# A change to a kernel

A Trainium2 kernel in raw Bass for eight cores. Each change is traced through the code before it is run; then its result is given, and at the end why.

## The inputs

From the reference program:

~~~python
kernel_name = 'mk_recurrent_d1_jaxref_4096_8803b8'
def setup_inputs(seed: int = 0):
    np.random.seed(seed)
    _w = jnp.asarray
    def _L0_attn_setup():
        import jax, jax.numpy as jnp
        import numpy as np
        EMBED = 4096
        H = 32
        KV = 8
        D = EMBED // H
        REP = H // KV
        def _rope(t, cos, sin):
            t = t.reshape(*t.shape[:-1], 2, D // 2)
            t1, t2 = (t[..., 0, :], t[..., 1, :])
            return jnp.concatenate([t1 * cos - t2 * sin, t1 * sin + t2 * cos], axis=-1)
        key = jax.random.key(seed)
        ks = jax.random.split(key, 7)
        B, S = (1, 2048)
        x = jax.random.normal(ks[0], (B, S, EMBED), dtype=jnp.float32)
        wq = jax.random.normal(ks[1], (EMBED, EMBED), dtype=jnp.float32) * 0.02
        bq = jax.random.normal(ks[2], (EMBED,), dtype=jnp.float32) * 0.02
        wk = jax.random.normal(ks[3], (EMBED, KV * D), dtype=jnp.float32) * 0.02
        bk = jax.random.normal(ks[4], (KV * D,), dtype=jnp.float32) * 0.02
        wv = jax.random.normal(ks[5], (EMBED, KV * D), dtype=jnp.float32) * 0.02
        bv = jax.random.normal(ks[6], (KV * D,), dtype=jnp.float32) * 0.02
        return {'x': x, 'wq': wq, 'bq': bq, 'wk': wk, 'bk': bk, 'wv': wv, 'bv': bv}
    _L0_attn_in = _L0_attn_setup()
    def _L0_ffn_setup():
        import jax, jax.numpy as jnp
        import numpy as np
        def sparsemax(z):
            E = z.shape[-1]
            z_sorted = -jnp.sort(-z, axis=-1)
            z_cum = jnp.cumsum(z_sorted, axis=-1)
            k = jnp.arange(1, E + 1, dtype=z.dtype)
            support = 1.0 + k * z_sorted > z_cum
            k_z = jnp.sum(support, axis=-1, keepdims=True)
            tau_sum = jnp.take_along_axis(z_cum, k_z.astype(jnp.int32) - 1, axis=-1)
            tau = (tau_sum - 1.0) / k_z.astype(z.dtype)
            return jnp.maximum(z - tau, 0.0)
        key = jax.random.key(seed)
        ks = jax.random.split(key, 6)
        B, S, D_IN, D_OUT, E, R = (8, 2048, 4096, 4096, 8, 16)
        x = jax.random.normal(ks[0], (B, S, D_IN), dtype=jnp.float32)
        W_base = jax.random.normal(ks[1], (D_OUT, D_IN), dtype=jnp.float32) * D_IN ** (-0.5)
        b_base = jax.random.normal(ks[2], (D_OUT,), dtype=jnp.float32) * 0.01
        W_router = jax.random.normal(ks[3], (E, D_IN), dtype=jnp.float32) * D_IN ** (-0.5)
        b_router = jnp.zeros((E,), dtype=jnp.float32)
        lora_A = jax.random.normal(ks[4], (E, D_IN, R), dtype=jnp.float32) * D_IN ** (-0.5)
        lora_B = jnp.zeros((E, R, D_OUT), dtype=jnp.float32)
        return {'x': x, 'W_base': W_base, 'b_base': b_base, 'W_router': W_router, 'b_router': b_router, 'lora_A': lora_A, 'lora_B': lora_B}
    _L0_ffn_in = _L0_ffn_setup()
    _d = {
        "L0_attn_x": _L0_attn_in["x"],
        "L0_attn_wq": _L0_attn_in["wq"],
        "L0_attn_bq": _L0_attn_in["bq"],
        "L0_attn_wk": _L0_attn_in["wk"],
        "L0_attn_bk": _L0_attn_in["bk"],
        "L0_attn_wv": _L0_attn_in["wv"],
        "L0_attn_bv": _L0_attn_in["bv"],
        "L0_ffn_W_base": _L0_ffn_in["W_base"],
        "L0_ffn_b_base": _L0_ffn_in["b_base"],
        "L0_ffn_W_router": _L0_ffn_in["W_router"],
        "L0_ffn_b_router": _L0_ffn_in["b_router"],
        "L0_ffn_lora_A": _L0_ffn_in["lora_A"],
        "L0_ffn_lora_B": _L0_ffn_in["lora_B"],
    }
    _x0 = _d["L0_attn_x"]
    _d["L0_attn_x"] = jax.random.normal(jax.random.fold_in(jax.random.key(seed), 1), (4, 2048, 4096), dtype=_x0.dtype)
    del _x0
    return _d
~~~

## The kernel

This version passes the check below.

~~~python
import numpy as np
from contextlib import ExitStack
import concourse.bass as bass
import concourse.mybir as mybir
from concourse.bass_utils import run_bass_kernel_spmd
F32 = mybir.dt.float32
BF16 = mybir.dt.bfloat16
AF = mybir.ActivationFunctionType
ALU = mybir.AluOpType
AX = mybir.AxisListType.X
DM = 4096
SEQ = 2048
NH = 16
NKV = 4
NT = 16
RSC = 0.08838834764831843
GUARD = (1.02 * RSC) ** 2
PRO = 64
FILLS = [("K", 0, b) for b in range(4)] + [("Q", 0, b) for b in range(4)]
for _h in range(NH):
    FILLS += [("G", _h, b) for b in range(4)]
    if _h % 4 == 1 and _h // 4 < 3:
        FILLS += [("K", _h // 4 + 1, b) for b in range(4)]
    if _h < NH - 1:
        FILLS += [("Q", _h + 1, b) for b in range(4)]
NMM = {"K": 32, "Q": 32, "G": 33}
COST = {"K": 1, "Q": 1, "G": 1}
def plan():
    steps = [[] for _ in range(PRO + 64 * NH)]
    done = [0] * len(FILLS)
    def spread(which, at):
        total = sum(NMM[FILLS[f][0]] * COST[FILLS[f][0]] for f in which)
        spent, k, j = 0, 0, 0
        for i, st in enumerate(at):
            while k < len(which) and spent * len(at) < total * (i + 1):
                f = which[k]
                kind = FILLS[f][0]
                need = (total * (i + 1) - spent * len(at) + COST[kind] * len(at) - 1) // (COST[kind] * len(at))
                n = min(NMM[kind] - j, max(1, need))
                steps[st].append((f, j, j + n))
                spent += n * COST[kind]
                j += n
                if j == NMM[kind]:
                    done[f] = st
                    k, j = k + 1, 0
    spread(list(range(8)), list(range(PRO)))
    f0 = 8
    for h in range(NH):
        n = 4 + (4 if h % 4 == 1 and h // 4 < 3 else 0) + (4 if h < NH - 1 else 0)
        base = PRO + 64 * h
        if h < NH - 1:
            spread(list(range(f0, f0 + n)), list(range(base, base + 64)))
        else:
            for b in range(4):
                spread([f0 + b], list(range(base + (0, 10, 24, 38)[b], base + (10, 24, 38, 52)[b])))
        f0 += n
    return steps, done
STEPS, DONE = plan()
ROPES = [f for f in range(len(FILLS)) if FILLS[f][0] != "G"]
GATES = [f for f in range(len(FILLS)) if FILLS[f][0] == "G"]
ROPE_OF = {f: i for i, f in enumerate(ROPES)}
GATE_OF = {(FILLS[f][1], FILLS[f][2]): i for i, f in enumerate(GATES)}
ROPE_Q = {(FILLS[f][1], FILLS[f][2]): i for i, f in enumerate(ROPES) if FILLS[f][0] == "Q"}
def at_step(fills, later, first=0):
    out = {}
    for i, f in enumerate(fills):
        out.setdefault(DONE[f] + later + (first if DONE[f] < PRO else 0), []).append(i)
    return out
ROPE_EV, ROPE_DO, ROPE_SQ = at_step(ROPES, 1), at_step(ROPES, 2), at_step(ROPES, 5)
ROPE_PT, ROPE_NM, ROPE_MX = at_step(ROPES, 6), at_step(ROPES, 8, 4), at_step(ROPES, 9, 4)
GATE_U, GATE_T, GATE_Y = at_step(GATES, 1), at_step(GATES, 3), at_step(GATES, 4)
LAST = PRO + 64 * NH + 10
BLOCKS = [FILLS[f][:2] for f in range(0, len(FILLS), 4)]
NB = len(BLOCKS)
BLOCK_AT = {}
for _w in range(2, NB):
    BLOCK_AT.setdefault(DONE[4 * (_w - 2) + 3] + 1, []).append(_w)
def av_steps(n):
    i = n % 16
    if n == 64 * NH:
        return [n - 3, n - 2, n - 1]
    if i == 0:
        return [n - 3, n - 2, n - 1] if n else []
    return [n - 3] if i >= 3 else []
def build_nc():
    nc = bass.Bass("TRN2", target_bir_lowering=False)
    xb = nc.dram_tensor("xb", [SEQ, DM], F32, kind="ExternalInput").ap()
    xr = nc.dram_tensor("xr", [64, 128, 512], F32, kind="ExternalInput").ap()
    wvp = nc.dram_tensor("wvp", [128, 32 * 512], F32, kind="ExternalInput").ap()
    law = nc.dram_tensor("law", [128, 32 * 136], F32, kind="ExternalInput").ap()
    wblk = nc.dram_tensor("wblk", [NB, 128, 33 * 128], F32, kind="ExternalInput").ap()
    bq2 = nc.dram_tensor("bq2", [128, NH], F32, kind="ExternalInput").ap()
    bk2 = nc.dram_tensor("bk2", [128, NKV], F32, kind="ExternalInput").ap()
    bb2 = nc.dram_tensor("bb2", [128, NH], F32, kind="ExternalInput").ap()
    bvr = nc.dram_tensor("bvr", [1, 512], F32, kind="ExternalInput").ap()
    brr = nc.dram_tensor("brr", [1, 8], F32, kind="ExternalInput").ap()
    cosf = nc.dram_tensor("cosf", [128, SEQ], F32, kind="ExternalInput").ap()
    ssin = nc.dram_tensor("ssin", [128, SEQ], F32, kind="ExternalInput").ap()
    i128 = nc.dram_tensor("i128", [128, 128], F32, kind="ExternalInput").ap()
    m32 = nc.dram_tensor("m32", [128, 128], F32, kind="ExternalInput").ap()
    out = nc.dram_tensor("out", [64, 128, 512], F32, kind="ExternalOutput").ap()
    es = ExitStack()
    SB = lambda n, sh, d: es.enter_context(nc.sbuf_tensor(n, sh, d))
    with es:
        xnt = SB("xnt", [128, 4 * 32 * 512], BF16)
        vt = SB("vt", [128, 16 * 4 * 130], BF16)
        ar = SB("ar", [128, 32000], BF16)
        c_id = SB("c_id", [128, 128], BF16)
        c_m32 = SB("c_m32", [128, 128], BF16)
        c_bq = SB("c_bq", [128, NH], F32)
        c_bk = SB("c_bk", [128, NKV], F32)
        c_bb = SB("c_bb", [128, NH], F32)
        c_br = SB("c_br", [128, 8], F32)
        c_eps = SB("c_eps", [128, 1], F32)
        c_scr = SB("c_scr", [128, 1], F32)
        kmx = SB("kmx", [128, 4], F32)
        part = SB("part", [128, 32], BF16)
        nmx = SB("nmx", [128, 2], F32)
        kmax2 = SB("kmax2", [128, 2], F32)
        qmx = SB("qmx", [128, 8], F32)
        bnd2 = SB("bnd2", [128, 8], F32)
        c_half = SB("c_half", [128, 1], F32)
        root = SB("root", [128, 8], F32)
        cneg = SB("cneg", [128, 8], F32)
        rz = SB("rz", [128, 4], F32)
        bank = [es.enter_context(nc.psum_tensor(f"pb{i}", [128, 512], F32)) for i in range(8)]
        xn4 = xnt[:].rearrange("p (tb fc c) -> p tb fc c", tb=4, c=512)
        vt4 = vt[:].rearrange("p (t k c) -> p t k c", t=16, c=130)
        def b16(o, n):
            return ar[:, o // 2:o // 2 + n]
        def f32(o, n):
            return ar[:, o // 2:o // 2 + 2 * n].bitcast(F32)
        wslot = [b16(0, 4224), b16(8448, 4224)]
        c_cos, c_sin = b16(16896, 2048), b16(20992, 2048)
        qch = [b16(25088 + 1024 * i, 512) for i in range(5)]
        qraw, qsw = b16(30208, 512), b16(31232, 512)
        exps = [b16(32256 + 1024 * i, 512) for i in range(4)]
        ych = [b16(36352 + 1024 * i, 512) for i in range(4)]
        turned, wide, wideT = b16(44544, 512), f32(45568, 32), f32(45696, 32)
        ubuf, tbuf, prod = f32(40448, 512), f32(42496, 512), f32(44544, 512)
        xo = [f32(46592, 512), f32(48640, 512)]
        yfeat = b16(50688, 512)
        hwT = b16(51712, 2048)
        kt = [b16(55808, 2048), b16(59904, 2048)]
        wv4 = b16(0, 16384).rearrange("p (k fc c) -> p k fc c", k=4, c=128)
        xs = [b16(32768, 4096), b16(40960, 4096), b16(51712, 4096)]
        bvrow = f32(49152, 512)
        law3 = b16(32768, 4352).rearrange("p (fc c) -> p fc c", c=136)
        bst = f32(60416, 48)
        mv = f32(60608, 2)
        sdv, rsd, nmr = f32(60616, 1), f32(60620, 1), f32(60624, 1)
        htok = b16(59904, 2048)
        zl, rv, mf = f32(41984, 128), f32(42496, 128), f32(43008, 128)
        tau, sr, cnt, rc = f32(43520, 16), f32(43584, 16), f32(43648, 16), f32(43712, 16)
        z3, rv3, mf3 = (a.rearrange("p (t c) -> p t c", c=8) for a in (zl, rv, mf))
        sem = lambda n: es.enter_context(nc.semaphore(n))
        s_cst, s_id, s_m32, s_law, s_cs = sem("s_cst"), sem("s_id"), sem("s_m32"), sem("s_law"), sem("s_cs")
        s_x = [sem("s_x0"), sem("s_x1"), sem("s_x2")]
        s_wv = [sem(f"s_wv{i}") for i in range(4)]
        s_w = [sem("s_w0"), sem("s_w1")]
        s_xl = [sem("s_xl0"), sem("s_xl1")]
        s_out = [sem("s_out0"), sem("s_out1")]
        s_yt = sem("s_yt")
        s_tr, s_v, s_lg, s_fill, s_s, s_av = sem("s_tr"), sem("s_v"), sem("s_lg"), sem("s_fill"), sem("s_s"), sem("s_av")
        s_prt = sem("s_prt")
        s_nrm, s_htr = sem("s_nrm"), sem("s_htr")
        s_fev = [sem("s_fev0"), sem("s_fev1")]
        s_sd, s_tev, s_exp, s_sq, s_t, s_hwT = sem("s_sd"), sem("s_tev"), sem("s_exp"), sem("s_sq"), sem("s_t"), sem("s_hwT")
        s_ini, s_var, s_xn, s_vadd, s_lev, s_hw = sem("s_ini"), sem("s_var"), sem("s_xn"), sem("s_vadd"), sem("s_lev"), sem("s_hw")
        s_rope, s_nmax, s_bq, s_y, s_avf, s_res = sem("s_rope"), sem("s_nmax"), sem("s_bq"), sem("s_y"), sem("s_avf"), sem("s_res")
        s_root, s_bnd = sem("s_root"), sem("s_bnd")
        block = es.enter_context(nc.Block())
        @block.gpsimd
        def _(e):
            def x_load(t):
                e.dma_start(out=xs[t % 3], in_=xb[128 * t:128 * t + 128, :]).then_inc(s_x[t % 3], 16)
            def wv_load(k):
                e.dma_start(out=wv4[:, k, :, :].rearrange("p fc c -> p (fc c)"),
                            in_=wvp[:, 4096 * k:4096 * k + 4096]).then_inc(s_wv[k], 16)
            x_load(0)
            e.dma_start(out=c_id[:], in_=i128).then_inc(s_id, 16)
            e.dma_start(out=c_m32[:], in_=m32).then_inc(s_m32, 16)
            x_load(1)
            wv_load(0)
            x_load(2)
            wv_load(1)
            for t in range(3, NT):
                e.wait_ge(s_tr, 4 * (t - 2))
                x_load(t)
                if t < 5:
                    wv_load(t - 1)
            e.wait_ge(s_tr, 4 * NT)
            e.dma_start(out=law3.rearrange("p fc c -> p (fc c)"), in_=law).then_inc(s_law, 16)
            e.wait_ge(s_v, NT)
            e.dma_start(out=wslot[0], in_=wblk[0]).then_inc(s_w[0], 16)
            e.dma_start(out=c_cos, in_=cosf).then_inc(s_cs, 16)
            e.dma_start(out=c_sin, in_=ssin).then_inc(s_cs, 16)
            e.dma_start(out=wslot[1], in_=wblk[1]).then_inc(s_w[1], 16)
            for st in range(LAST):
                for r in ROPE_MX.get(st, ()):
                    kind, h, b = FILLS[ROPES[r]]
                    if kind == "Q":
                        u = 4 * h + b
                        e.wait_ge(s_bq, u + 1)
                        e.tensor_tensor(root[:, u % 8:u % 8 + 1], bnd2[:, u % 8:u % 8 + 1], c_half[:],
                                        ALU.pow).then_inc(s_root, 1)
                        e.wait_ge(s_root, u + 1)
                        e.tensor_scalar(cneg[:, u % 8:u % 8 + 1], root[:, u % 8:u % 8 + 1], -1.0, None,
                                        ALU.mult).then_inc(s_bnd, 1)
                for w in BLOCK_AT.get(st, ()):
                    e.wait_ge(s_fill, 4 * (w - 2) + 4)
                    e.dma_start(out=wslot[w % 2], in_=wblk[w]).then_inc(s_w[w % 2], 16)
        @block.sync
        def _(e):
            e.dma_start(out=c_bq[:], in_=bq2).then_inc(s_cst, 16)
            e.dma_start(out=c_bk[:], in_=bk2).then_inc(s_cst, 16)
            e.dma_start(out=c_bb[:], in_=bb2).then_inc(s_cst, 16)
            e.dma_start(out=c_br[:], in_=brr.partition_broadcast(128)).then_inc(s_cst, 16)
            e.dma_start(out=bvrow, in_=bvr.partition_broadcast(128)).then_inc(s_cst, 16)
            e.wait_ge(s_vadd, NT)
            for u in range(2):
                e.dma_start(out=xo[u], in_=xr[u]).then_inc(s_xl[u], 16)
            for st in range(LAST):
                n = st - PRO
                for g in GATE_Y.get(st, ()):
                    e.wait_ge(s_y, g + 1)
                    if g >= 1:
                        e.wait_ge(s_yt, 16 * g)
                    if g >= 4:
                        e.wait_ge(s_avf, g - 3)
                    e.dma_start_transpose(out=ych[g % 4].rearrange("p (t c) -> p t c", c=128), in_=yfeat).then_inc(s_yt, 16)
                if n % 16 == 1 and 1 < n <= 64 * NH + 1:
                    u = n // 16 - 1
                    e.wait_ge(s_res, u + 1)
                    e.dma_start(out=out[u], in_=xo[u % 2]).then_inc(s_out[u % 2], 16)
                    if u + 2 < 64:
                        e.wait_ge(s_out[u % 2], 16 * (u // 2 + 1))
                        e.dma_start(out=xo[u % 2], in_=xr[u + 2]).then_inc(s_xl[u % 2], 16)
            e.wait_ge(s_out[0], 16 * 32)
            e.wait_ge(s_out[1], 16 * 32)
        @block.vector
        def _(e):
            e.memset(vt4[:, :, :, 128:130], 2.0)
            e.memset(c_half[:], 0.5)
            e.memset(c_eps[:], 1e-5).then_inc(s_ini, 1)
            def vadd(t):
                e.wait_ge(s_v, t + 1)
                if t == 0:
                    e.wait_ge(s_cst, 80)
                e.tensor_tensor(vt4[:, t, :, 0:128], bank[4 + t % 4][:].rearrange("p (k c) -> p k c", c=128),
                                bvrow.rearrange("p (k c) -> p k c", c=128), ALU.add).then_inc(s_vadd, 1)
            for t in range(NT):
                x = xs[t % 3]
                e.wait_ge(s_x[t % 3], 16 * (t // 3 + 1))
                for i in range(8):
                    e.bn_stats(bst[:, 6 * i:6 * i + 6], x[:, 512 * i:512 * i + 512])
                e.drain()
                e.bn_aggr(mv, bst).then_inc(s_var, 1)
                e.wait_ge(s_sd, t + 1)
                e.reciprocal(rsd, sdv)
                e.drain()
                e.tensor_scalar(nmr, mv[:, 0:1], rsd, -1.0, ALU.mult, ALU.mult)
                e.drain()
                e.tensor_scalar(x, x, rsd, nmr, ALU.mult, ALU.add).then_inc(s_xn, 1)
                if t == 4:
                    vadd(0)
                if t == 5:
                    vadd(1)
                    vadd(2)
                if t >= 5:
                    vadd(t - 2)
            vadd(NT - 2)
            vadd(NT - 1)
            for t in range(NT):
                e.wait_ge(s_lg, t + 1)
                e.tensor_tensor(z3[:, t, :], bank[t % 2][:, 128:136], c_br[:], ALU.add)
                e.tensor_copy(htok[:, 128 * t:128 * t + 128], bank[t % 2][:, 0:128]).then_inc(s_lev, 1)
            tau_b = tau.unsqueeze(2).to_broadcast([128, 16, 8])
            def sparse_first():
                e.drain()
                e.reduce_sum(tau, z3, axis=AX)
                e.drain()
                e.tensor_scalar(tau, tau, -1.0, 0.125, ALU.add, ALU.mult)
            def sparse_turn():
                e.drain()
                e.tensor_tensor(rv3, z3, tau_b, ALU.subtract)
                e.drain()
                e.tensor_scalar(rv, rv, 0.0, None, ALU.max)
                e.drain()
                e.tensor_scalar(mf, rv, 1e30, 1.0, ALU.mult, ALU.min)
                e.reduce_sum(sr, rv3, axis=AX)
                e.drain()
                e.reduce_sum(cnt, mf3, axis=AX)
                e.drain()
                e.reciprocal(rc, cnt)
                e.drain()
                e.scalar_tensor_tensor(out=sr, in0=sr, scalar=-1.0, in1=rc, op0=ALU.add, op1=ALU.mult)
                e.drain()
                e.tensor_tensor(tau, tau, sr, ALU.add)
            def sparse_end():
                e.drain()
                e.tensor_tensor(rv3, z3, tau_b, ALU.subtract)
                e.drain()
                e.tensor_scalar(rv, rv, 0.0, None, ALU.max)
                e.drain()
                h3 = htok.rearrange("p (g c) -> p g c", c=16)
                e.tensor_tensor(h3, h3, rv.unsqueeze(2).to_broadcast([128, 128, 16]), ALU.mult).then_inc(s_hw, 1)
            def finish(u):
                h, b = u // 4, u % 4
                e.wait_ge(s_av, 16 * (u + 1))
                e.wait_ge(s_yt, 16 * (GATE_OF[(h, b)] + 1))
                e.wait_ge(s_xl[u % 2], 16 * (u // 2 + 1))
                for k in range(2):
                    zc = bank[3 + k][:].rearrange("p (i c) -> p i c", c=256)[:, :, 128]
                    e.reciprocal(rz[:, 2 * k:2 * k + 2], zc)
                e.drain()
                if u >= 1:
                    e.wait_ge(s_res, u)
                for i in range(4):
                    mm = e.scalar_tensor_tensor(out=prod[:, 128 * i:128 * i + 128],
                                                in0=bank[3 + i // 2][:, 256 * (i % 2):256 * (i % 2) + 128],
                                                scalar=rz[:, i:i + 1], in1=ych[b][:, 128 * i:128 * i + 128],
                                                op0=ALU.mult, op1=ALU.mult)
                mm.then_inc(s_avf, 1)
                e.drain()
                e.tensor_tensor(xo[u % 2], prod, xo[u % 2], ALU.add).then_inc(s_res, 1)
            def rope(r):
                f = ROPES[r]
                kind, h, b = FILLS[f]
                e.wait_ge(s_fev[f % 2], f // 2 + 1)
                if r == 0:
                    e.wait_ge(s_cs, 32)
                if r >= 1:
                    e.wait_ge(s_prt, r)
                e.tensor_copy(qsw[0:64, :], qraw[64:128, :])
                e.tensor_copy(qsw[64:128, :], qraw[0:64, :])
                e.drain()
                e.tensor_tensor(qraw, qraw, c_cos[:, 512 * b:512 * b + 512], ALU.mult)
                e.tensor_tensor(qsw, qsw, c_sin[:, 512 * b:512 * b + 512], ALU.mult)
                e.drain()
                if kind == "Q":
                    c = 4 * h + b
                    if c >= 5:
                        e.wait_ge(s_s, 16 * (c - 4))
                    dst = qch[c % 5]
                else:
                    if h >= 2:
                        e.wait_ge(s_s, 256 * (h - 1))
                    dst = kt[h % 2][:, 512 * b:512 * b + 512]
                e.tensor_tensor(dst, qraw, qsw, ALU.add).then_inc(s_rope, 1)
            def norm_part(r, ends):
                e.wait_ge(s_sq, r + 1)
                if ends:
                    e.wait_ge(s_res, ends)
                if r >= 1:
                    e.wait_ge(s_prt, r)
                if r >= 2:
                    e.wait_ge(s_nrm, r - 1)
                e.transpose(turned, qsw)
                e.drain()
                with nc.allow_low_precision(reason="quarter sums of the squares in the norm bound, as the squares"):
                    e.reduce_sum(part[:, 16 * (r % 2):16 * (r % 2) + 16], turned.rearrange("p (b j) -> p b j", j=32),
                                 axis=AX).then_inc(s_prt, 1)
            def norm_max(r, ends):
                kind, h, b = FILLS[ROPES[r]]
                e.wait_ge(s_nrm, r + 1)
                if ends:
                    e.wait_ge(s_res, ends)
                e.reduce_max(nmx[:, r % 2:r % 2 + 1], bank[7][:, 0:16], axis=AX).then_inc(s_nmax, 1)
                e.drain()
                e.tensor_copy(wide, nmx[:, r % 2:r % 2 + 1].to_broadcast([128, 32]))
                e.drain()
                e.transpose(wideT, wide)
                e.drain()
                if kind == "K":
                    e.reduce_max(kmx[:, b:b + 1], wideT, axis=AX)
                    if b == 3:
                        e.drain()
                        e.reduce_max(kmax2[:, h % 2:h % 2 + 1], kmx[:], axis=AX)
                else:
                    u = 4 * h + b
                    e.reduce_max(qmx[:, u % 8:u % 8 + 1], wideT, axis=AX)
                    e.drain()
                    e.tensor_scalar(bnd2[:, u % 8:u % 8 + 1], qmx[:, u % 8:u % 8 + 1], kmax2[:, h // 4 % 2:h // 4 % 2 + 1], GUARD,
                                    ALU.mult, ALU.mult).then_inc(s_bq, 1)
            def gate_u(g):
                f = GATES[g]
                h = FILLS[f][1]
                e.wait_ge(s_fill, f + 1)
                if g >= 1:
                    e.wait_ge(s_y, g)
                e.tensor_scalar(ubuf, bank[5 + f % 2][:], c_bb[:, h:h + 1], None, ALU.add).then_inc(s_fev[f % 2], 1)
            def gate_y(g):
                e.wait_ge(s_t, g + 1)
                if g >= 1:
                    e.wait_ge(s_yt, 16 * g)
                e.scalar_tensor_tensor(out=yfeat, in0=tbuf, scalar=1.0, in1=ubuf,
                                       op0=ALU.add, op1=ALU.mult).then_inc(s_y, 1)
            for st in range(LAST):
                n = st - PRO
                if n % 16 == 1 and 1 < n <= 64 * NH + 1:
                    finish(n // 16 - 1)
                if st == 0:
                    sparse_first()
                if st in range(2, 42, 5):
                    sparse_turn()
                if st == 44:
                    sparse_end()
                for g in GATE_U.get(st, ()):
                    gate_u(g)
                for g in GATE_Y.get(st, ()):
                    gate_y(g)
                for r in ROPE_DO.get(st, ()):
                    rope(r)
                ends = min(max((n - 1) // 16, 0), 64)
                for r in ROPE_PT.get(st, ()):
                    norm_part(r, ends)
                for r in ROPE_MX.get(st, ()):
                    norm_max(r, ends)
        @block.scalar
        def _(e):
            e.wait_ge(s_ini, 1)
            e.activation(c_scr[:], c_eps[:], AF.Sqrt, bias=c_eps[:], scale=1.0)
            for t in range(NT):
                e.wait_ge(s_var, t + 1)
                e.activation(sdv, mv[:, 1:2], AF.Sqrt, bias=c_eps[:], scale=1.0).then_inc(s_sd, 1)
                tb, c0 = t // 4, 128 * (t % 4)
                for i in range(4):
                    e.wait_ge(s_tr, t * 4 + i + 1)
                    e.copy(xn4[:, tb, 8 * i:8 * i + 8, c0:c0 + 128],
                           bank[i][:].bitcast(BF16).rearrange("p (fc c) -> p fc c", c=128)).then_inc(s_tev, 1)
            for st in range(LAST):
                n = st - PRO
                if 0 <= n < 64 * NH:
                    u = n // 16
                    if n % 16 == 0:
                        e.wait_ge(s_bnd, u + 1)
                    e.wait_ge(s_s, n + 1)
                    if n >= 4:
                        e.wait_ge(s_av, n - 3)
                    e.activation(exps[n % 4], bank[n % 3][:], AF.Exp, bias=cneg[:, u % 8:u % 8 + 1],
                                 scale=RSC).then_inc(s_exp, 1)
                for r in ROPE_EV.get(st, ()):
                    f = ROPES[r]
                    kind, h, b = FILLS[f]
                    e.wait_ge(s_fill, f + 1)
                    if r == 0:
                        e.wait_ge(s_cst, 80)
                    else:
                        e.wait_ge(s_rope, r)
                    e.activation(qraw, bank[5 + f % 2][:], AF.Identity,
                                 bias=(c_bq if kind == "Q" else c_bk)[:, h:h + 1], scale=1.0).then_inc(s_fev[f % 2], 1)
                for g in GATE_T.get(st, ()):
                    f = GATES[g]
                    e.wait_ge(s_fev[f % 2], f // 2 + 1)
                    if g >= 1:
                        e.wait_ge(s_y, g)
                    e.activation(tbuf, ubuf, AF.Tanh, bias=0.0, scale=0.5).then_inc(s_t, 1)
                for r in ROPE_SQ.get(st, ()):
                    kind, h, b = FILLS[ROPES[r]]
                    e.wait_ge(s_rope, r + 1)
                    src = qch[(4 * h + b) % 5] if kind == "Q" else kt[h % 2][:, 512 * b:512 * b + 512]
                    e.activation(qsw, src, AF.Square, bias=0.0, scale=1.0).then_inc(s_sq, 1)
                if st == 50:
                    for k in range(2):
                        e.wait_ge(s_htr, k + 1)
                        e.copy(hwT[:, 1024 * k:1024 * k + 1024], bank[3 + k][:].bitcast(BF16)).then_inc(s_hwT, 1)
        @block.tensor
        def _(e):
            def tile_of(t):
                return xn4[:, t // 4, :, 128 * (t % 4):128 * (t % 4) + 128]
            def turn(t):
                if t == 0:
                    e.wait_ge(s_id, 16)
                e.wait_ge(s_xn, t + 1)
                for i in range(4):
                    if t >= 1:
                        e.wait_ge(s_tev, 4 * (t - 1) + i + 1)
                    pt = bank[i][:].bitcast(BF16)
                    for j in range(8):
                        fc = 8 * i + j
                        mm = e.transpose(pt[:, 128 * j:128 * j + 128], xs[t % 3][:, 128 * fc:128 * fc + 128], c_id[:])
                    mm.then_inc(s_tr, 1)
            def value(t, k, n):
                e.wait_ge(s_tev, 4 * t + 4)
                e.wait_ge(s_wv[k + n - 1], 16)
                if t >= 4:
                    e.wait_ge(s_vadd, t - 3)
                for fc in range(32):
                    mm = e.matmul(bank[4 + t % 4][:, 128 * k:128 * (k + n)], tile_of(t)[:, fc, :],
                                  wv4[:, k:k + n, fc, :], start=fc == 0, stop=fc == 31)
                if k + n == 4:
                    mm.then_inc(s_v, 1)
            turn(0)
            value(0, 0, 1)
            turn(1)
            value(1, 0, 1)
            value(0, 1, 1)
            turn(2)
            value(1, 1, 1)
            value(2, 0, 1)
            value(2, 1, 1)
            value(0, 2, 1)
            value(1, 2, 1)
            turn(3)
            value(2, 2, 1)
            value(3, 0, 1)
            value(3, 1, 1)
            value(3, 2, 1)
            value(0, 3, 1)
            turn(4)
            value(1, 3, 1)
            value(2, 3, 1)
            value(3, 3, 1)
            for t in range(4, NT):
                if t + 1 < NT:
                    turn(t + 1)
                value(t, 0, 4)
            e.wait_ge(s_law, 16)
            for t in range(NT):
                if t >= 2:
                    e.wait_ge(s_lev, t - 1)
                else:
                    e.wait_ge(s_tev, 4 * NT)
                for fc in range(32):
                    mm = e.matmul(bank[t % 2][:, 0:136], tile_of(t)[:, fc, :], law3[:, fc, :], start=fc == 0, stop=fc == 31)
                mm.then_inc(s_lg, 1)
            def fill(f, j0, j1):
                kind, h, b = FILLS[f]
                w = f // 4
                ps = bank[5 + f % 2]
                wt = wslot[w % 2]
                if j0 == 0:
                    if f % 4 == 0:
                        e.wait_ge(s_w[w % 2], 16 * (w // 2 + 1))
                    if f == 0:
                        e.wait_ge(s_vadd, NT)
                    elif f == 1:
                        e.wait_ge(s_vadd, NT)
                    else:
                        e.wait_ge(s_fev[f % 2], f // 2)
                for j in range(j0, j1):
                    if kind == "G":
                        if f == GATES[0] and j == 32:
                            e.wait_ge(s_hwT, 2)
                        mm = e.matmul(ps[:], wt[:, 128 * j:128 * j + 128],
                                      xn4[:, b, j, :] if j < 32 else hwT[:, 512 * b:512 * b + 512],
                                      start=j == 0, stop=j == 32)
                    else:
                        mm = e.matmul(ps[:], wt[:, 128 * j:128 * j + 128], xn4[:, b, j, :], start=j == 0, stop=j == 31)
                if j1 == NMM[kind]:
                    mm.then_inc(s_fill, 1)
            def values(m):
                u, i = m // 16, m % 16
                e.wait_ge(s_exp, m + 1)
                if m == 0:
                    e.wait_ge(s_hwT, 2)
                elif i == 0:
                    e.wait_ge(s_avf, u)
                for k in range(4):
                    mm = e.matmul(bank[3 + k // 2][:, 256 * (k % 2):256 * (k % 2) + 129],
                                  exps[m % 4][:, 128 * k:128 * k + 128], vt4[:, i, u // 16, 0:129],
                                  start=i == 0 and k % 2 == 0, stop=i == 15, skip_group_check=True)
                mm.then_inc(s_av, 1)
            for st in range(PRO + 64 * NH + 1):
                n = st - PRO
                if 0 <= n < 64 * NH:
                    u, i = n // 16, n % 16
                    h, b = u // 4, u % 4
                    if i == 0:
                        e.wait_ge(s_rope, ROPE_Q[(h, b)] + 1)
                    if n < 3:
                        e.wait_ge(s_lev, NT)
                    else:
                        e.wait_ge(s_exp, n - 2)
                    e.matmul(bank[n % 3][:], kt[h // 4 % 2][:, 128 * i:128 * i + 128], qch[u % 5],
                             start=True, stop=True).then_inc(s_s, 1)
                if st < PRO + 64 * NH:
                    for f, j0, j1 in STEPS[st]:
                        fill(f, j0, j1)
                for r in ROPE_NM.get(st, ()):
                    e.wait_ge(s_prt, r + 1)
                    if r >= 1:
                        e.wait_ge(s_nmax, r)
                    else:
                        e.wait_ge(s_m32, 16)
                        e.wait_ge(s_lev, NT)
                    e.matmul(bank[7][:, 0:16], c_m32[:], part[:, 16 * (r % 2):16 * (r % 2) + 16],
                             start=True, stop=True).then_inc(s_nrm, 1)
                if st == 48:
                    e.wait_ge(s_hw, 1)
                    for t in range(NT):
                        mm = e.transpose(bank[3 + t // 8][:].bitcast(BF16)[:, 128 * (t % 8):128 * (t % 8) + 128],
                                         htok[:, 128 * t:128 * t + 128], c_id[:])
                        if t % 8 == 7:
                            mm.then_inc(s_htr, 1)
                if n >= 0:
                    for m in av_steps(n):
                        values(m)
    return nc
def _host_consts():
    inv = 10000.0 ** (-(np.arange(0, 128, 2, dtype=np.float64) / 128.0))
    t = np.arange(SEQ, dtype=np.float64)
    ang = inv[:, None] * t[None, :]
    cos = np.cos(ang)
    sin = np.sin(ang)
    return dict(cosf=np.concatenate([cos, cos], 0).astype(np.float32),
                ssin=np.concatenate([-sin, sin], 0).astype(np.float32),
                m32=np.tile(np.eye(32, dtype=np.float32), (4, 4)),
                i128=np.eye(128, dtype=np.float32))
def _cols(m):
    return np.ascontiguousarray(m.reshape(32, 128, -1).transpose(1, 0, 2).reshape(128, -1))
_NC = None
def kernel(L0_attn_x, L0_attn_wq, L0_attn_bq, L0_attn_wk, L0_attn_bk, L0_attn_wv,
           L0_attn_bv, L0_ffn_W_base, L0_ffn_b_base, L0_ffn_W_router, L0_ffn_b_router,
           L0_ffn_lora_A, L0_ffn_lora_B):
    global _NC
    if _NC is None:
        _NC = build_nc()
    nc = _NC
    x = np.ascontiguousarray(np.asarray(L0_attn_x, dtype=np.float32))
    wq, bq = np.asarray(L0_attn_wq, np.float32), np.asarray(L0_attn_bq, np.float32)
    wk, bk = np.asarray(L0_attn_wk, np.float32), np.asarray(L0_attn_bk, np.float32)
    wv, bv = np.asarray(L0_attn_wv, np.float32), np.asarray(L0_attn_bv, np.float32)
    wb, bb = np.asarray(L0_ffn_W_base, np.float32).T, np.asarray(L0_ffn_b_base, np.float32)
    la = np.asarray(L0_ffn_lora_A, np.float32).transpose(1, 0, 2).reshape(DM, 128)
    lb = np.asarray(L0_ffn_lora_B, np.float32).reshape(128, DM)
    wr = np.asarray(L0_ffn_W_router, np.float32).T
    C = _host_consts()
    C["law"] = _cols(np.concatenate([la, wr], 1))
    C["brr"] = np.ascontiguousarray(np.asarray(L0_ffn_b_router, np.float32).reshape(1, 8))
    halves = []
    for p in range(2):
        m = dict(C)
        wblk = np.zeros((NB, 128, 33 * 128), np.float32)
        for i, (kind, h) in enumerate(BLOCKS):
            if kind == "K":
                c0 = (p * NKV + h) * 128
                wblk[i, :, :4096] = _cols(wk[:, c0:c0 + 128])
            else:
                c0 = (p * NH + h) * 128
                wblk[i, :, :4096] = _cols((wq if kind == "Q" else wb)[:, c0:c0 + 128])
                if kind == "G":
                    wblk[i, :, 4096:] = lb[:, c0:c0 + 128]
        m["wblk"] = wblk
        m["wvp"] = np.concatenate([_cols(wv[:, c:c + 128]) for c in range(p * 512, p * 512 + 512, 128)], 1)
        m["bq2"] = np.ascontiguousarray(bq[p * 2048:p * 2048 + 2048].reshape(NH, 128).T)
        m["bk2"] = np.ascontiguousarray(bk[p * 512:p * 512 + 512].reshape(NKV, 128).T)
        m["bvr"] = np.ascontiguousarray(bv[p * 512:p * 512 + 512].reshape(1, 512))
        m["bb2"] = np.ascontiguousarray(bb[p * 2048:p * 2048 + 2048].reshape(NH, 128).T)
        halves.append(m)
    in_maps = []
    for c in range(8):
        m = dict(halves[c % 2])
        xc = x[c // 2]
        m["xb"] = xc
        xh = xc[:, (c % 2) * 2048:(c % 2) * 2048 + 2048].reshape(4, 4, 128, NH, 128)
        m["xr"] = np.ascontiguousarray(xh.transpose(3, 0, 2, 1, 4).reshape(64, 128, 512))
        in_maps.append(m)
    res = run_bass_kernel_spmd(nc, in_maps, core_ids=list(range(8)))
    outp = np.empty((4, SEQ, DM), dtype=np.float32)
    for c in range(8):
        o = res.results[c]["out"].reshape(NH, 4, 128, 4, 128).transpose(1, 3, 2, 0, 4)
        outp[c // 2, :, (c % 2) * 2048:(c % 2) * 2048 + 2048] = o.reshape(SEQ, 2048)
    return outp
~~~

## The check

Each version is built for the chip and then run in the instruction-level simulator with its race detector on. The run must end, and the outputs must be finite and agree with the reference within bounds. A version can fail by a data race, a semaphore race, a deadlock, NaN or inf, wrong values, a read of memory that it has not written, or a refusal by the build. The simulator fills memory that was never written with NaN and refuses most reads of bytes that still belong to an earlier tile.

## Change 1, to the kernel above

~~~diff
--- before.py
+++ after.py
@@ -13,6 +13,7 @@
 NH = 16
 NKV = 4
 NT = 16
+NPT = 5
 RSC = 0.08838834764831843
 GUARD = (1.02 * RSC) ** 2
 PRO = 64
@@ -52,7 +53,7 @@
             spread(list(range(f0, f0 + n)), list(range(base, base + 64)))
         else:
             for b in range(4):
-                spread([f0 + b], list(range(base + (0, 10, 24, 38)[b], base + (10, 24, 38, 52)[b])))
+                spread([f0 + b], list(range(base + (0, 9, 23, 37)[b], base + (9, 23, 37, 51)[b])))
         f0 += n
     return steps, done
 STEPS, DONE = plan()
@@ -135,13 +136,14 @@
         qch = [b16(25088 + 1024 * i, 512) for i in range(5)]
         qraw, qsw = b16(30208, 512), b16(31232, 512)
         exps = [b16(32256 + 1024 * i, 512) for i in range(4)]
-        ych = [b16(36352 + 1024 * i, 512) for i in range(4)]
+        yft = [b16(36352 + 1024 * i, 512) for i in range(3)]
+        yc = b16(39424, 512)
         turned, wide, wideT = b16(44544, 512), f32(45568, 32), f32(45696, 32)
         ubuf, tbuf, prod = f32(40448, 512), f32(42496, 512), f32(44544, 512)
         xo = [f32(46592, 512), f32(48640, 512)]
-        yfeat = b16(50688, 512)
         hwT = b16(51712, 2048)
         kt = [b16(55808, 2048), b16(59904, 2048)]
+        yps = bank[7][:, 256:512]
         wv4 = b16(0, 16384).rearrange("p (k fc c) -> p k fc c", k=4, c=128)
         xs = [b16(32768, 4096), b16(40960, 4096), b16(51712, 4096)]
         bvrow = f32(49152, 512)
@@ -149,6 +151,7 @@
         bst = f32(60416, 48)
         mv = f32(60608, 2)
         sdv, rsd, nmr = f32(60616, 1), f32(60620, 1), f32(60624, 1)
+        id32, m32f = f32(51200, 128), f32(61952, 128)
         htok = b16(59904, 2048)
         zl, rv, mf = f32(41984, 128), f32(42496, 128), f32(43008, 128)
         tau, sr, cnt, rc = f32(43520, 16), f32(43584, 16), f32(43648, 16), f32(43712, 16)
@@ -156,30 +159,34 @@
         sem = lambda n: es.enter_context(nc.semaphore(n))
         s_cst, s_id, s_m32, s_law, s_cs = sem("s_cst"), sem("s_id"), sem("s_m32"), sem("s_law"), sem("s_cs")
         s_x = [sem("s_x0"), sem("s_x1"), sem("s_x2")]
+        s_xp = [[sem(f"s_xp{t}_{q}") for q in range(4)] for t in range(NPT)]
         s_wv = [sem(f"s_wv{i}") for i in range(4)]
         s_w = [sem("s_w0"), sem("s_w1")]
         s_xl = [sem("s_xl0"), sem("s_xl1")]
         s_out = [sem("s_out0"), sem("s_out1")]
-        s_yt = sem("s_yt")
         s_tr, s_v, s_lg, s_fill, s_s, s_av = sem("s_tr"), sem("s_v"), sem("s_lg"), sem("s_fill"), sem("s_s"), sem("s_av")
-        s_prt = sem("s_prt")
+        s_prt, s_yt = sem("s_prt"), sem("s_yt")
         s_nrm, s_htr = sem("s_nrm"), sem("s_htr")
         s_fev = [sem("s_fev0"), sem("s_fev1")]
+        s_yc = sem("s_yc")
         s_sd, s_tev, s_exp, s_sq, s_t, s_hwT = sem("s_sd"), sem("s_tev"), sem("s_exp"), sem("s_sq"), sem("s_t"), sem("s_hwT")
-        s_ini, s_var, s_xn, s_vadd, s_lev, s_hw = sem("s_ini"), sem("s_var"), sem("s_xn"), sem("s_vadd"), sem("s_lev"), sem("s_hw")
+        s_ini, s_idc, s_mc, s_var, s_xn, s_vadd, s_lev, s_hw = sem("s_ini"), sem("s_idc"), sem("s_mc"), sem("s_var"), sem("s_xn"), sem("s_vadd"), sem("s_lev"), sem("s_hw")
         s_rope, s_nmax, s_bq, s_y, s_avf, s_res = sem("s_rope"), sem("s_nmax"), sem("s_bq"), sem("s_y"), sem("s_avf"), sem("s_res")
         s_root, s_bnd = sem("s_root"), sem("s_bnd")
         block = es.enter_context(nc.Block())
         @block.gpsimd
         def _(e):
             def x_load(t):
-                e.dma_start(out=xs[t % 3], in_=xb[128 * t:128 * t + 128, :]).then_inc(s_x[t % 3], 16)
+                if t < NPT:
+                    for q in range(4):
+                        e.dma_start(out=xs[t % 3][:, 1024 * q:1024 * q + 1024],
+                                    in_=xb[128 * t:128 * t + 128, 1024 * q:1024 * q + 1024]).then_inc(s_xp[t][q], 16)
+                else:
+                    e.dma_start(out=xs[t % 3], in_=xb[128 * t:128 * t + 128, :]).then_inc(s_x[t % 3], 16)
             def wv_load(k):
                 e.dma_start(out=wv4[:, k, :, :].rearrange("p fc c -> p (fc c)"),
                             in_=wvp[:, 4096 * k:4096 * k + 4096]).then_inc(s_wv[k], 16)
             x_load(0)
-            e.dma_start(out=c_id[:], in_=i128).then_inc(s_id, 16)
-            e.dma_start(out=c_m32[:], in_=m32).then_inc(s_m32, 16)
             x_load(1)
             wv_load(0)
             x_load(2)
@@ -212,6 +219,9 @@
                     e.dma_start(out=wslot[w % 2], in_=wblk[w]).then_inc(s_w[w % 2], 16)
         @block.sync
         def _(e):
+            e.dma_start(out=id32, in_=i128).then_inc(s_id, 16)
+            e.wait_ge(s_tr, 12)
+            e.dma_start(out=m32f, in_=m32).then_inc(s_m32, 16)
             e.dma_start(out=c_bq[:], in_=bq2).then_inc(s_cst, 16)
             e.dma_start(out=c_bk[:], in_=bk2).then_inc(s_cst, 16)
             e.dma_start(out=c_bb[:], in_=bb2).then_inc(s_cst, 16)
@@ -222,13 +232,6 @@
                 e.dma_start(out=xo[u], in_=xr[u]).then_inc(s_xl[u], 16)
             for st in range(LAST):
                 n = st - PRO
-                for g in GATE_Y.get(st, ()):
-                    e.wait_ge(s_y, g + 1)
-                    if g >= 1:
-                        e.wait_ge(s_yt, 16 * g)
-                    if g >= 4:
-                        e.wait_ge(s_avf, g - 3)
-                    e.dma_start_transpose(out=ych[g % 4].rearrange("p (t c) -> p t c", c=128), in_=yfeat).then_inc(s_yt, 16)
                 if n % 16 == 1 and 1 < n <= 64 * NH + 1:
                     u = n // 16 - 1
                     e.wait_ge(s_res, u + 1)
@@ -249,10 +252,15 @@
                     e.wait_ge(s_cst, 80)
                 e.tensor_tensor(vt4[:, t, :, 0:128], bank[4 + t % 4][:].rearrange("p (k c) -> p k c", c=128),
                                 bvrow.rearrange("p (k c) -> p k c", c=128), ALU.add).then_inc(s_vadd, 1)
+            e.wait_ge(s_id, 16)
+            e.tensor_copy(c_id[:], id32).then_inc(s_idc, 1)
             for t in range(NT):
                 x = xs[t % 3]
-                e.wait_ge(s_x[t % 3], 16 * (t // 3 + 1))
+                if t >= NPT:
+                    e.wait_ge(s_x[t % 3], 16 * (t // 3 - (NPT - 1 - t % 3) // 3))
                 for i in range(8):
+                    if t < NPT and i % 2 == 0:
+                        e.wait_ge(s_xp[t][i // 2], 16)
                     e.bn_stats(bst[:, 6 * i:6 * i + 6], x[:, 512 * i:512 * i + 512])
                 e.drain()
                 e.bn_aggr(mv, bst).then_inc(s_var, 1)
@@ -261,8 +269,11 @@
                 e.drain()
                 e.tensor_scalar(nmr, mv[:, 0:1], rsd, -1.0, ALU.mult, ALU.mult)
                 e.drain()
-                e.tensor_scalar(x, x, rsd, nmr, ALU.mult, ALU.add).then_inc(s_xn, 1)
+                e.tensor_scalar(x[:, :2048], x[:, :2048], rsd, nmr, ALU.mult, ALU.add).then_inc(s_xn, 1)
+                e.tensor_scalar(x[:, 2048:], x[:, 2048:], rsd, nmr, ALU.mult, ALU.add).then_inc(s_xn, 1)
                 if t == 4:
+                    e.wait_ge(s_m32, 16)
+                    e.tensor_copy(c_m32[:], m32f).then_inc(s_mc, 1)
                     vadd(0)
                 if t == 5:
                     vadd(1)
@@ -306,9 +317,8 @@
                 h3 = htok.rearrange("p (g c) -> p g c", c=16)
                 e.tensor_tensor(h3, h3, rv.unsqueeze(2).to_broadcast([128, 128, 16]), ALU.mult).then_inc(s_hw, 1)
             def finish(u):
-                h, b = u // 4, u % 4
                 e.wait_ge(s_av, 16 * (u + 1))
-                e.wait_ge(s_yt, 16 * (GATE_OF[(h, b)] + 1))
+                e.wait_ge(s_yc, u + 1)
                 e.wait_ge(s_xl[u % 2], 16 * (u // 2 + 1))
                 for k in range(2):
                     zc = bank[3 + k][:].rearrange("p (i c) -> p i c", c=256)[:, :, 128]
@@ -319,7 +329,7 @@
                 for i in range(4):
                     mm = e.scalar_tensor_tensor(out=prod[:, 128 * i:128 * i + 128],
                                                 in0=bank[3 + i // 2][:, 256 * (i % 2):256 * (i % 2) + 128],
-                                                scalar=rz[:, i:i + 1], in1=ych[b][:, 128 * i:128 * i + 128],
+                                                scalar=rz[:, i:i + 1], in1=yc[:, 128 * i:128 * i + 128],
                                                 op0=ALU.mult, op1=ALU.mult)
                 mm.then_inc(s_avf, 1)
                 e.drain()
@@ -392,9 +402,9 @@
                 e.tensor_scalar(ubuf, bank[5 + f % 2][:], c_bb[:, h:h + 1], None, ALU.add).then_inc(s_fev[f % 2], 1)
             def gate_y(g):
                 e.wait_ge(s_t, g + 1)
-                if g >= 1:
-                    e.wait_ge(s_yt, 16 * g)
-                e.scalar_tensor_tensor(out=yfeat, in0=tbuf, scalar=1.0, in1=ubuf,
+                if g >= 3:
+                    e.wait_ge(s_yt, g - 2)
+                e.scalar_tensor_tensor(out=yft[g % 3], in0=tbuf, scalar=1.0, in1=ubuf,
                                        op0=ALU.add, op1=ALU.mult).then_inc(s_y, 1)
             for st in range(LAST):
                 n = st - PRO
@@ -440,6 +450,12 @@
                         e.wait_ge(s_av, n - 3)
                     e.activation(exps[n % 4], bank[n % 3][:], AF.Exp, bias=cneg[:, u % 8:u % 8 + 1],
                                  scale=RSC).then_inc(s_exp, 1)
+                if n % 16 == 15 and 0 <= n < 64 * NH:
+                    u = n // 16
+                    e.wait_ge(s_yt, u + 1)
+                    if u >= 1:
+                        e.wait_ge(s_avf, u)
+                    e.copy(yc, yps.bitcast(BF16)).then_inc(s_yc, 1)
                 for r in ROPE_EV.get(st, ()):
                     f = ROPES[r]
                     kind, h, b = FILLS[f]
@@ -471,9 +487,10 @@
                 return xn4[:, t // 4, :, 128 * (t % 4):128 * (t % 4) + 128]
             def turn(t):
                 if t == 0:
-                    e.wait_ge(s_id, 16)
-                e.wait_ge(s_xn, t + 1)
+                    e.wait_ge(s_idc, 1)
                 for i in range(4):
+                    if i % 2 == 0:
+                        e.wait_ge(s_xn, 2 * t + i // 2 + 1)
                     if t >= 1:
                         e.wait_ge(s_tev, 4 * (t - 1) + i + 1)
                     pt = bank[i][:].bitcast(BF16)
@@ -482,33 +499,34 @@
                         mm = e.transpose(pt[:, 128 * j:128 * j + 128], xs[t % 3][:, 128 * fc:128 * fc + 128], c_id[:])
                     mm.then_inc(s_tr, 1)
             def value(t, k, n):
-                e.wait_ge(s_tev, 4 * t + 4)
                 e.wait_ge(s_wv[k + n - 1], 16)
                 if t >= 4:
                     e.wait_ge(s_vadd, t - 3)
                 for fc in range(32):
+                    if fc % 8 == 0:
+                        e.wait_ge(s_tev, 4 * t + fc // 8 + 1)
                     mm = e.matmul(bank[4 + t % 4][:, 128 * k:128 * (k + n)], tile_of(t)[:, fc, :],
                                   wv4[:, k:k + n, fc, :], start=fc == 0, stop=fc == 31)
                 if k + n == 4:
                     mm.then_inc(s_v, 1)
             turn(0)
+            turn(1)
             value(0, 0, 1)
-            turn(1)
             value(1, 0, 1)
+            turn(2)
+            value(2, 0, 1)
             value(0, 1, 1)
-            turn(2)
             value(1, 1, 1)
-            value(2, 0, 1)
             value(2, 1, 1)
+            turn(3)
+            value(3, 0, 1)
+            value(3, 1, 1)
             value(0, 2, 1)
             value(1, 2, 1)
-            turn(3)
             value(2, 2, 1)
-            value(3, 0, 1)
-            value(3, 1, 1)
             value(3, 2, 1)
+            turn(4)
             value(0, 3, 1)
-            turn(4)
             value(1, 3, 1)
             value(2, 3, 1)
             value(3, 3, 1)
@@ -562,6 +580,7 @@
                                   exps[m % 4][:, 128 * k:128 * k + 128], vt4[:, i, u // 16, 0:129],
                                   start=i == 0 and k % 2 == 0, stop=i == 15, skip_group_check=True)
                 mm.then_inc(s_av, 1)
+            norms = 0
             for st in range(PRO + 64 * NH + 1):
                 n = st - PRO
                 if 0 <= n < 64 * NH:
@@ -583,8 +602,11 @@
                     if r >= 1:
                         e.wait_ge(s_nmax, r)
                     else:
-                        e.wait_ge(s_m32, 16)
+                        e.wait_ge(s_mc, 1)
                         e.wait_ge(s_lev, NT)
+                    if n >= 16:
+                        e.wait_ge(s_yc, n // 16)
+                    norms = r + 1
                     e.matmul(bank[7][:, 0:16], c_m32[:], part[:, 16 * (r % 2):16 * (r % 2) + 16],
                              start=True, stop=True).then_inc(s_nrm, 1)
                 if st == 48:
@@ -594,6 +616,15 @@
                                          htok[:, 128 * t:128 * t + 128], c_id[:])
                         if t % 8 == 7:
                             mm.then_inc(s_htr, 1)
+                if n >= 0 and n % 16 == 15:
+                    u = n // 16
+                    e.wait_ge(s_y, GATE_OF[(u // 4, u % 4)] + 1)
+                    e.wait_ge(s_nmax, norms)
+                    if u >= 1:
+                        e.wait_ge(s_yc, u)
+                    for i in range(4):
+                        mm = e.transpose(yps.bitcast(BF16)[:, 128 * i:128 * i + 128], yft[u % 3][:, 128 * i:128 * i + 128], c_id[:])
+                    mm.then_inc(s_yt, 1)
                 if n >= 0:
                     for m in av_steps(n):
                         values(m)
~~~

### Trace

1. Hunks in order.
- `NPT = 5`; last-head gate fills move one step earlier.
- `ych` and `yfeat` go; `yft` (3 slots), `yc` and `yps = bank[7][:, 256:512]` arrive. `id32` and `m32f` are staging buffers.
- New semaphores: 20 `s_xp`, `s_yc`, `s_idc`, `s_mc`. `s_yt` is now counted by TensorE.
- GpSimd loads the first five x tiles in quarters; constants move to the sync queue behind `s_tr` 12; the transposing DMA goes.
- Vector copies the constants, waits per quarter, normalises in halves (two `s_xn`); `finish` reads `yc`; `gate_y` writes `yft`.
- Scalar copies `yps` to `yc`; TensorE waits more finely, reorders `value`/`turn`, guards norms with `s_yc`, and transposes y.

2. Bytes in `ar` (64000 per partition). `yft` takes 36352–39424, `yc` 39424–40448, and `ubuf` starts at 40448. `id32` is 51200–51712: `bvrow` ends at 51200, `xs[2]` and `hwT` start at 51712, so it is alone. `m32f` is 61952–62464, above `nmr` (ends 60628) and inside `htok`/`kt[1]`. Vector reads `m32f` at t=4 and writes `htok` itself much later, after many drains. `yft` and `yc` lie over `law3` and `xs[0]`; vector reaches `gate_y` only after its `s_lg` waits, and scalar reaches `yc` only after a TensorE transpose. No live overlap.

3. Constants. The sync DMAs are float32 to float32, so no cast occurs on a hardware queue. `e.wait_ge(s_id, 16)` precedes the copy to `c_id`; TensorE waits `s_idc` 1. `m32f` is loaded after `s_tr` 12, that is, turns 0 to 2. Could that close a cycle with vector's `s_m32` wait at t=4? Turn 2 needs only vector t≤2, scalar evacuations and `value(0,0,1)`, `value(1,0,1)`, which need `wv_load(0)`. No vadd stands in between, so it resolves. The first norm waits `s_mc`.

4. x loads. Quarter q covers columns 1024q to 1024q+1023; `bn_stats` i=0,2,4,6 wait for q=0..3 before reading. For whole loads: t=5 gives 16·(1−2//3)=16; t=6 gives 16·(2−4//3)=16; t=7 gives 16·(2−3//3)=16; t=8 gives 32; t=15 (slot 0) gives 16·(5−1)=64, and slot 0 has whole loads 6, 9, 12, 15. The counts are exact. Slot reuse still waits `s_tr` 4(t−2), the end of turn t−3.

5. Halves. `s_xn` reaches 2t+1 after columns 0–2047 and 2t+2 after the rest. `turn` waits 2t+1 before i=0 (i=0,1 read fc 0–15) and 2t+2 before i=2. Both halves read `rsd` and `nmr`, rewritten only after later drains. Right.

6. `value`: at fc=0,8,16,24 it waits 4t+1..4t+4, matching the four evacuations. New order: each (t,k) group finishes before another opens in its bank. A later group's start clears bits but not data, as the Trainium skill's PSUM page states, so finished columns survive. The k=3 groups run t=0,1,2,3, giving `s_v` 1..4 in vadd order. `turn(4)` now precedes `value(0,3,1)`: vector t=4 bumps `s_xn` before its `vadd(0)`, so the turn gets what it needs. `turn(5)` needs vector past `vadd(0)`, and `s_v` 1 was issued earlier. `wv_load(3)` needs only `s_tr` 8.

7. y transposes. `yps` is 256 float32 columns, or 512 bf16; four 128×128 bf16 transposes fill it, each `yft` block becoming token by feature, the old `ych` layout. Output dtype equals input dtype and pairs are aligned. Scalar may read bf16 from PSUM. Gate index g equals u, so `yft[u%3]` matches `yft[g%3]`.

8. Reuse. `gate_y` g≥3 waits `s_yt` g−2, so transpose set g−3 is complete. `yps` rewrite for u waits `s_yc` u. `yc` rewrite waits `s_avf` u, the last `prod` multiply of `finish(u-1)`; `finish(u)` waits `s_yc` u+1. For u=0, 1 and 63 the counts fit; step n=1023 is the 64th set.

9. Bank 7 now serves three engines. Does a norm write or `reduce_max` meet the scalar copy? A norm at n≥16 waits `s_yc` n//16; sets issued so far are u≤n//16−1, since at n%16=15 the norm comes before the set. Transposes wait `s_nmax` `norms`, so no pending `norm_max` reads remain during the set or copy. Below n=16 no set has been issued. The bank is exclusive in each phase.

10. Does `e.wait_ge(s_nmax, norms)` close a cycle? Vector's `norm_max` comes one step after the norm. If a norm falls at n%16=15, vector must reach n+1, while scalar at n is held at `s_yt` before its `ROPE_EV`, `GATE_T` and `ROPE_SQ`. The schedule decides it.
- Eight-fill head, 260 matmuls over 64 steps: gates end at 7, 16, 24, 32; Q at 40, 48, 55, 63. Norms at 48, 56, 63, 71. The third is at 63: this is the dangerous case.
- Vector at local 64 before that `norm_max` would need a rope with DONE 62, a gate with DONE 60 (its tanh at 63) or 63, or a norm part with DONE 58. None exists. `ends` is 4h+3, and `finish(4h+2)` ran at 49. So `norm_max` runs and the transposes proceed.
- Twelve-fill heads (388): G 5, 10, 16, 21; K 26, 32, 37, 42; Q 48, 53, 58, 63. Norms at 34, 40, 45, 50, 56, 61, 66, 71; none is at 15 mod 16.
- Prologue norms end at step 75, n=11.
For norms at n−1 or earlier, vector needs only scalar steps up to n−1. No cycle.

11. Gate readiness. The sets come at local 15, 31, 47, 63. `gate_y` runs at 11, 20, 28, 36; in twelve-fill heads at 9, 14, 20, 25; in the last head fills end at 8, 22, 36, 50, so y at 12, 26, 40, 54. All precede. The earliest `yft` reuse, g=4h+3 at 25, needs the set of local 15, whose own inputs are earlier. `s_yc` u+1 comes at scalar step 16u+15, before vector's `finish(u)` at 16u+17.

12. Leftovers. The removed sync loop leaves no reference to `ych` or `yfeat`, and every `s_yt` wait now counts by one. The added semaphores leave the total under 100 of the 256 on the core, of which some are reserved. Whether twelve queued quarter DMAs strain the GpSimd descriptor ring, the printed lines do not show; they split the same bytes.

13. Weighing: no fault found. The riskiest access is bank 7's sharing, with the norm at local 63 beside the `s_nmax` wait; it closes through `e.wait_ge(s_yc, n // 16)` and `e.wait_ge(s_nmax, norms)`, with no scalar-dependent vector work at that step. The forecast is a pass.

Verdict before the run: it passes the check (chance of passing: 86 in 100).

### Result

The version passed the check. It also gave the right result on a Trainium2 chip.

## Why change 1 passed

A near version failed with a data race:

~~~text
PsumBankConflict: PSUM bank conflict (core 0): PE WRITE(pb7) and the earlier DVE READ(pb7) both use PSUM bank 7, partitions 0-31, and nothing orders them: the earlier instruction is DVE instruction #421 and engine PE is only synchronized with DVE instructions through #420.
Prior Instruction I-1401 : DVE TensorReduce out=[dt.float32@nmx_set+1:[[2, 128], [1, 1]]] in=[dt.float32@pb7_set:[[512, 128], [1, 16]]] op=AluOpType.max axis=AxisListType.X  update:S[s_nmax]++1
[cut]
~~~

From that version to this one:

~~~diff
--- before.py
+++ after.py
@@ -54,5 +54,5 @@
         else:
             for b in range(4):
-                spread([f0 + b], list(range(base + (0, 10, 24, 38)[b], base + (10, 24, 38, 52)[b])))
+                spread([f0 + b], list(range(base + (0, 9, 23, 37)[b], base + (9, 23, 37, 51)[b])))
         f0 += n
     return steps, done
@@ -451,6 +451,6 @@
                     e.activation(exps[n % 4], bank[n % 3][:], AF.Exp, bias=cneg[:, u % 8:u % 8 + 1],
                                  scale=RSC).then_inc(s_exp, 1)
-                if n % 16 == 0 and 16 <= n <= 64 * NH:
-                    u = n // 16 - 1
+                if n % 16 == 15 and 0 <= n < 64 * NH:
+                    u = n // 16
                     e.wait_ge(s_yt, u + 1)
                     if u >= 1:
@@ -581,4 +581,5 @@
                                   start=i == 0 and k % 2 == 0, stop=i == 15, skip_group_check=True)
                 mm.then_inc(s_av, 1)
+            norms = 0
             for st in range(PRO + 64 * NH + 1):
                 n = st - PRO
@@ -604,4 +605,7 @@
                         e.wait_ge(s_mc, 1)
                         e.wait_ge(s_lev, NT)
+                    if n >= 16:
+                        e.wait_ge(s_yc, n // 16)
+                    norms = r + 1
                     e.matmul(bank[7][:, 0:16], c_m32[:], part[:, 16 * (r % 2):16 * (r % 2) + 16],
                              start=True, stop=True).then_inc(s_nrm, 1)
@@ -616,4 +620,5 @@
                     u = n // 16
                     e.wait_ge(s_y, GATE_OF[(u // 4, u % 4)] + 1)
+                    e.wait_ge(s_nmax, norms)
                     if u >= 1:
                         e.wait_ge(s_yc, u)
~~~

The risk is bank 7, which holds the norm columns `bank[7][:, 0:16]` and the y transposes in `yps = bank[7][:, 256:512]`. Disjoint columns do not help: the PSUM page keeps engines apart by bank and quadrant, and the checker's message applies the same rule.

In the near version nothing ordered `norm_max`'s `reduce_max` before a later PE write. The message names that read by `nmx+1` (an odd `r`) and says PE was synchronized only through DVE #420. The write is the u=0 transposes: the next norm matmul already waits `s_nmax`. By the code, `norm_max(7)` runs at n=12, directly after `gate_y(0)` at n=11. The set at n=15 waits only for `s_y`, which that `gate_y` raises, so the reduce after it stays unordered. Counted without drains and waits, `gate_y(0)` is DVE instruction #420 and that reduce is #421, as in the message.

The passing version sets `norms = r + 1` at each norm and has TensorE do `e.wait_ge(s_nmax, norms)` before the transposes, so every issued norm has been read. The other direction is kept by `e.wait_ge(s_yc, n // 16)`, which holds a norm write until scalar has copied the earlier sets out. The new wait makes no cycle: at local 63, vector's `norm_max` at 64 needs nothing scalar does at 63 or later.

The trace in hindsight. Steps 9 and 10 decided it: 9 closes bank 7 by the two waits, 10 shows the second closes no cycle. Its schedules recount correctly (norms 48, 56, 63, 71; twelve-fill 34 to 71; prologue ending at n=11).

Three loose or false wordings. Step 1: "constants move to the sync queue behind `s_tr` 12"; the `id32` load is issued before that wait, as step 3's use of `s_id` requires. Step 9: "Below `n=16` no set has been issued"; set 0 is issued at n=15, after that step's norm place, and prologue norms end at n=11, so the conclusion stands. Step 11: the `yft` reuse by g=4h+3 at 25 is the tightest, ten steps after its set, but not the earliest; from head 1 on, g=4h already reuses a slot at local 9 to 12.

Step 10 calls local 63 "the dangerous case" for a cycle; the near race came at n=15. Step 12's ring doubt is settled by the chip run.

To carry over. When a new TensorE output is placed in a PSUM bank that another engine still reads, check for a wait on that reader's completion before the write, even for disjoint columns. Then check that the wait needs nothing the held engines have yet to do.
